# A change to a kernel

A Trainium2 kernel in raw Bass. Each change is traced through the code before it is run; then its result is given, and at the end why.

## The inputs

From the reference program:

~~~python
kernel_name = 'mk_prb_d1_jaxref_r8_b2efb3'
~~~

The reference program's inputs, by name, type and shape:

~~~text
L0_attn_x: float32 [8, 1024, 128]
L0_attn_ln_w: float32 [128]
L0_attn_ln_b: float32 [128]
L0_attn_W_in: float32 [772, 128]
L0_attn_conv_w: float32 [512, 4]
L0_attn_conv_b: float32 [512]
L0_attn_dt_bias: float32 [4]
L0_attn_A_log: float32 [4]
L0_attn_D: float32 [4]
L0_attn_rms_w: float32 [256]
L0_attn_W_out: float32 [128, 256]
L0_ffn_kernel_router_DE: float32 [128, 8]
L0_ffn_kernel_gating_EDF: float32 [8, 128, 256]
L0_ffn_kernel_up_EDF: float32 [8, 128, 256]
L0_ffn_kernel_down_EFD: float32 [8, 256, 128]
~~~

## The kernel

This version passes the check below. Parts that the changes do not touch are left out, as marked.

~~~python
from contextlib import ExitStack
import concourse.bass as bass
from concourse import mybir
F32 = mybir.dt.float32
F32R = mybir.dt.float32r
BF16 = mybir.dt.bfloat16
I32 = mybir.dt.int32
ALU = mybir.AluOpType
ACT = mybir.ActivationFunctionType
AX = mybir.AxisListType.X
P = 128
NB, SEQ, D = 8, 1024, 128
NT = NB * SEQ // P
NH, HD = 4, 64
DI = NH * HD
NS = 128
CONV = DI + 2 * NS
TAPS = 4
PADW = 4
SW = SEQ + PADW
GT = 512
GC = GT // P
NG = NB * SEQ // GT
SC = SEQ // P
NCT = CONV // P
NAT = NCT + DI // P
XT0, BT, CT, ZT0 = 0, 2, 3, 4
ORDER = (BT, CT, XT0, XT0 + 1, ZT0, ZT0 + 1)
HALO = TAPS - 1
E, F = 8, 256
K = 2
ROUTE = E + NH
PS = 2 * P
MP = K * NT * P // PS + E
ROW = D + 4
R = 4
TURN0, TURN1 = 2, MP // R
EPS = 1e-5
EXP_FLOOR = -104.0
MASKED = -1.0e30
def program(nc, x, ln_w, ln_b, w_in_t, w_dt, conv_w, conv_b, dt_bias, a_log, d_skip, rms_w, w_out_t,
            router, gate_w, up_w, down_w, out):
    ctx = ExitStack()
    with ctx:
        def sb(name, shape, dt=F32):
            return ctx.enter_context(nc.sbuf_tensor(name, shape, dt))
        def sem(name):
            return ctx.enter_context(nc.semaphore(name))
        bank = [ctx.enter_context(nc.psum_tensor(f"bank{i}", [P, 512], F32)) for i in range(8)]
        slots_d = nc.dram_tensor("slots_d", (MP * PS, ROW), F32, kind="Internal").ap()
        moe_d = nc.dram_tensor("moe_d", (K * NT * P, D), F32, kind="Internal").ap()
        cs_d = nc.dram_tensor("cs_d", (2, NT * NH * P), F32, kind="Internal").ap()
        ncs_d = nc.dram_tensor("ncs_d", (2 * NH, NT, P), F32, kind="Internal").ap()
# ... lines 54 to 91 left out
        l_sb = sb("l_sb", [P, 2, NH * P])
        m_sb = sb("m_sb", [P, 2, NH * P])
        xdt = sb("xdt", [P, 2, DI])
        xde = sb("xde", [P, 2, DI])
# ... lines 96 to 111 left out
        route_sb = raw[:, 2064:2064 + NT * ROUTE].rearrange("p (t c) -> p t c", c=ROUTE)
        xn2 = [m_sb[:, u, :] for u in range(2)]
        xt_g = [l_sb[:, u, :] for u in range(2)]
        te = [v.rearrange("p (t e) -> p t e", e=E) for v in
              [act[:, 3072 + i * 512:3072 + (i + 1) * 512] for i in range(6)]
              + [m_sb[:, 0, :], m_sb[:, 1, :], xde[:, :, :].rearrange("p a n -> p (a n)")]]
        th = [act[:, i * 256:(i + 1) * 256].rearrange("p (t h) -> p t h", h=NH) for i in range(6)]
        tv = [small[:, i * NT:(i + 1) * NT] for i in range(10)]
# ... lines 120 to 130 left out
        ddr0 = raw[:, 1440:1440 + 2 * NH * P // 2]
        ym = [raw[:, r * 2 * D:(r + 1) * 2 * D] for r in range(R)]
        ht = [raw[:, (2 * R + u * 4) * P:(2 * R + u * 4 + 4) * P] for u in range(2)]
        gu_raw = [raw[:, i * 1024:(i + 1) * 1024] for i in range(3)] + [act[:, 0:1024]]
        gu_hi, gu_lo = xw_hi[:, 0:E * 2 * F], xw_lo[:, 0:E * 2 * F]
# ... lines 136 to 162 left out
        (dd_done, l_done, front_done, b_done, m_done, xdt_done, xde_done, mid_done, yo_done, y_done, keep_done,
         state_done, yt_done, skip_done, gate_done, sq_done, o_done, o_kept, row_done, xn_done) = (sem(n) for n in (
            "dd_done", "l_done", "front_done", "b_done", "m_done", "xdt_done", "xde_done", "mid_done", "yo_done",
            "y_done", "keep_done", "state_done", "yt_done", "skip_done", "gate_done", "sq_done", "o_done", "o_kept",
            "row_done", "xn_done"))
        (xt_done, xts_done, gu_done, silu_m, h_done, ht_done, hts_done, id_done, out_done, ym_done) = (
            sem(n) for n in ("xt_done", "xts_done", "gu_done", "silu_m", "h_done", "ht_done", "hts_done", "id_done",
                             "out_done", "ym_done"))
        gu_hi_done, gu_lo_done, xhi_done = sem("gu_hi_done"), sem("gu_lo_done"), sem("xhi_done")
        ms_done, rms_sq, rms_done, resid_done, place_free, moe_sum, total_done = (sem(n) for n in (
            "ms_done", "rms_sq", "rms_done", "resid_done", "place_free", "moe_sum", "total_done"))
        def by_head(t):
            return t.rearrange("p (h c) -> p h c", h=NH)
        def tile_ix(nn):
            return bass.ds(nn, 1)
        def per_head(t, nn):
            return t[:, tile_ix(nn), :].rearrange("p a h -> p (a h)").unsqueeze(2).broadcast_to([P, NH, HD])
        block = ctx.enter_context(nc.Block())
        def over_sequences(eng, body):
            body(0)
            with eng.Fori(1, NB - 1) as b:
                body(b)
            body(NB - 1)
        def over_pairs(eng, stages, beside=()):
            def turn(m, checked):
                for r in range(R):
                    for fn, lag in stages:
                        if not checked or 0 <= m * R + r - lag < MP:
                            fn(m + (r - lag) // R, (r - lag) % R)
                    if not checked:
                        for fn in beside:
                            fn(m - TURN0, r)
            lags = [lag for _, lag in stages]
            assert (TURN1 - TURN0) * R == NT and 0 <= min(lags) and max(lags) <= R
            for m in range(TURN0):
                turn(m, True)
            with eng.Fori(TURN0, TURN1) as m:
                turn(m, False)
            for m in range(TURN1, -(-(MP + max(lags)) // R)):
                turn(m, True)
        def is_first(m):
            return isinstance(m, int) and m <= 0
        def is_last(b):
            return isinstance(b, int) and b == NB - 1
        def group_act(g):
            return act[:, (g % 2) * NAT * GT:(g % 2 + 1) * NAT * GT].rearrange("p (t n) -> p t n", n=GT)
        def in_group(j):
            return slice((j % GC) * P, (j % GC + 1) * P)
        @block.sync
        def _(sp):
# ... lines 213 to 235 left out
            def dd_loads(b):
                for i in range(SC // 2):
                    if not (is_first(b) and i < 2):
                        sp.wait_ge(dd_done, b * SC + 2 * i - 2)
                    n = b * SC + 2 * i
                    sp.dma_start(dd_l[0:8, i % 2, :, :].bitcast(F32), ncs_d[:, bass.ds(n, 2), :])\
                        .then_inc(ld_dd[i % 2], 16)
                    sp.dma_start(dd_r[8:10, i % 2, :].bitcast(F32), cs_d[:, bass.ds(n * NH * P, 2 * NH * P)])\
                        .then_inc(ld_dd[i % 2], 16)
            over_sequences(sp, dd_loads)
            def gate_up_load(dst, e, n, signal):
                for g, w in enumerate((gate_w, up_w)):
                    sp.dma_start(dst.rearrange("p (e g f) -> p e g f", e=n, g=2)[:, :, g, :],
                                 w[e:e + n].rearrange("e d f -> d e f")).then_inc(signal, 16)
# ... lines 250 to 258 left out
            def slot_load(m, r):
                if not is_first(m):
                    sp.wait_ge(id_done, (m - 1) * R + r + 1)
                sp.dma_start(rows[:, r, :, :], slots_d[bass.ds((m * R + r) * PS, PS), :]
                             .rearrange("(p c) v -> p c v", c=2)).then_inc(ld_slot[r], 16)
            def load_again(m, r):
                sp.wait_ge(place_free, m * R + r + 1)
                sp.dma_start(x_again[r], x[:, tile_ix(m * R + r), :].rearrange("p a d -> p (a d)"))\
                    .then_inc(ld_again[r], 16)
# ... lines 268 to 283 left out
        def _(pool):
            n = [0]
            def chain(ins):
                n[0] += 1
                ins.then_inc(pool_chain, 1)
                pool.wait_ge(pool_chain, n[0])
# ... lines 290 to 317 left out
            def inputs_to_end(nn, u):
                pool.wait_ge(xdt_done, nn + 1)
                nc.gpsimd.tensor_tensor(by_head(xde[:, u, :]), by_head(xdt[:, u, :]), per_head(e_end, nn),
                                        ALU.mult).then_inc(xde_done, 1)
            def prepare_rows(b, j):
                nn, r = b * SC + j, j % R
                if not (is_first(b) and j < R):
                    pool.wait_ge(slots_done, 1)
                    pool.wait_ge(scat[r], 16 * K * (b * 2 + j // R))
# ... lines 327 to 329 left out
                                      slot_i[:, tile_ix(nn), :].rearrange("p a k -> p (a k)")).then_inc(row_done, 1)
                pool.wait_ge(xn_done, nn + 1)
                pool.sem_inc(scatters, 1)
                nc.gpsimd.tensor_copy(rows[:, r, 1, 0:D], rows[:, r, 0, 0:D]).then_inc(row_done, 1)
                pool.wait_ge(row_done, 3 * (nn + 1))
                pool.sem_inc(scatters, 1)
            def scatter(r, c):
                nc.gpsimd.indirect_dma_start(
                    out=slots_d, out_offset=bass.IndirectOffsetOnAxis(ap=slot_st[:, r, c:c + 1], axis=0),
                    in_=rows[:, r, c, :], in_offset=None).then_inc(scat[r], 16)
            def sequence(b):
                for j in range(SC):
                    nn = b * SC + j
                    if j:
                        pool.wait_ge(state_done, nn)
                        nc.gpsimd.tensor_tensor(by_head(state_k[:, :]), by_head(state[:, :]),
                                                per_head(e_tot, nn), ALU.mult).then_inc(keep_done, 1)
                    prepare_rows(b, j)
                    scatter(j % R, 0)
                    if not (is_last(b) and j == SC - 1):
                        inputs_to_end(nn + 1, (j + 1) % 2)
                    scatter(j % R, 1)
            inputs_to_end(0, 0)
            over_sequences(pool, sequence)
            def moe_scatter(m, r):
                pool.wait_ge(id_done, m * R + r + 1)
                pool.wait_ge(ym_done, m * R + r + 1)
                pool.sem_inc(scatters, 1)
                for c in range(2):
                    nc.gpsimd.indirect_dma_start(
                        out=moe_d, out_offset=bass.IndirectOffsetOnAxis(ap=slot_st[:, r, c:c + 1], axis=0),
                        in_=ym[r][:, c * D:(c + 1) * D], in_offset=None,
                        bounds_check=K * NT * P - 1, oob_is_err=False).then_inc(st_moe[r], 16)
            over_pairs(pool, [(moe_scatter, 0)])
            for k in range(7):
                pool.wait_ge(ld_sum[k], 32)
                nc.gpsimd.tensor_tensor(y_ch[k % 4][0], y_ch[k % 4][0], y_ch[k % 4][1], ALU.add).then_inc(moe_sum, 1)
        @block.scalar
        def _(act_e):
            A = nc.scalar.activation
            n = [0]
            def chain(ins):
                n[0] += 1
                ins.then_inc(act_chain, 1)
                act_e.wait_ge(act_chain, n[0])
            act_e.wait_ge(var_done, 1)
            A(t_b, t_a, ACT.Sqrt).then_inc(sq_r1, 1)
            act_e.wait_ge(q_done, 1)
            A(sq2, q_in, ACT.Sqrt).then_inc(sq_q, 1)
            act_e.wait_ge(ld_w, 16 * 12)
            A(a_pos, alog_in, ACT.Exp).then_inc(a_exp, 1)
            act_e.wait_ge(w_ln_done, 1)
            A(w_hi[:, :], w_ln, ACT.Copy).then_inc(w_hi_done, 1)
            for i in range(2):
                A(wo_sb[:, i, :], wo_raw[:, i, :], ACT.Copy, scale=rms_c[:, i:i + 1]).then_inc(w_hi_done, 1)
            def group(it):
                for u in range(2):
                    g = it * 2 + u
                    act_e.wait_ge(a_tp, g + 1)
                    if not is_first(it):
                        act_e.wait_ge(a_rt, g - 1)
                        act_e.wait_ge(a_lo, g - 1)
                    A(xt_g[u], bank[u][:, :], ACT.Copy).then_inc(a_xt, 1)
                    act_e.wait_ge(sq_q, 1)
                    act_e.wait_ge(a_xt, g + 1)
                    A(xw_hi[:, bass.ds(it * SW + PADW + u * GT, GT)], xt_g[u], ACT.Copy).then_inc(a_hi, 1)
            group(0)
            with act_e.Fori(1, NB) as it:
                group(it)
            act_e.wait_ge(dabs, 1)
            A(th[2], th[1], ACT.Exp, scale=-1.0).then_inc(dexp, 1)
            act_e.wait_ge(cs_copied, 2)
            A(e_cs[:, :, :], cs_sb[:, :, :], ACT.Exp).then_inc(e_done, 1)
            A(e_tot[:, :, :], th[5], ACT.Exp).then_inc(e_done, 1)
            act_e.wait_ge(dsub_done, 1)
            A(e_end[:, :, :], th[3], ACT.Exp).then_inc(e_done, 1)
            def keep_proj(g6, i, par):
                act_e.wait_ge(proj_ps, g6 + i + 1)
                t = ORDER[i]
                A(proj[:, t, HALO:] if t < NCT else group_act(par)[:, t, :], bank[0][:, :], ACT.Identity,
                  bias=proj_b[:, t:t + 1]).then_inc(proj_done, 1)
            def tap0(g6, i, par):
                act_e.wait_ge(proj_done, g6 + i + 1)
                t = ORDER[i]
                A(group_act(par)[:, t, :], proj[:, t, HALO:], ACT.Identity, bias=cb_c[:, t:t + 1],
                  scale=taps[:, t, HALO:]).then_inc(tap0_done, 1)
            def halo(g, par):
                src = proj[:, :, GT:] if par else xw_hi[:, 0:HALO].bitcast(F32).unsqueeze(1).broadcast_to([P, NCT, HALO])
                A(proj[:, :, 0:HALO], src, ACT.Copy).then_inc(halo_done, 1)
                act_e.wait_ge(halo_done, g + 1)
            def silu(g, par):
                act_e.wait_ge(taps_done, (g + 1) * NCT * HALO)
                act_e.wait_ge(proj_done, (g + 1) * NAT)
                conv, gate = (act[:, (par * NAT + t) * GT:(par * NAT + t + n) * GT]
                              for t, n in ((0, NCT), (NCT, NAT - NCT)))
                A(conv, conv, ACT.Silu).then_inc(silu_done, 1)
                A(gate, gate, ACT.Silu).then_inc(gate_silu, 1)
            def decays(nn, u):
                act_e.wait_ge(dd_done, nn + 1)
                A(l_sb[:, u, :], bank[2][:, :], ACT.Exp).then_inc(l_done, 1)
            act_e.wait_ge(e_done, 3)
            halo(0, 0)
            for i in range(NAT):
                keep_proj(0, i, 0)
                if i < NCT:
                    tap0(0, i, 0)
            act_e.wait_ge(gap_done, 1)
            A(te[3], te[1], ACT.Exp).then_inc(gap_exp, 1)
            act_e.wait_ge(top2_done, 1)
            A(tv[4], tv[3], ACT.Exp).then_inc(top2_exp, 1)
            silu(0, 0)
            decays(0, 0)
            act_e.wait_ge(dp_done, 1)
            A(tv[7], tv[6], ACT.Exp).then_inc(dp_exp, 1)
            act_e.wait_ge(norm_done, 2)
            act_e.wait_ge(st_zero, 16 * 8)
            act_e.wait_ge(slots_done, 1)
            def row(nn, r, uses):
                act_e.wait_ge(norm_done, 2)
                if uses is not None:
                    act_e.wait_ge(scat[r], 16 * K * uses)
                t = tile_ix(nn)
                A(rows[:, r, 0, 0:D], x_sb[:, t, :].rearrange("p a d -> p (a d)"), ACT.Identity,
                  bias=nmr1[:, t], scale=r1[:, t]).then_inc(xn_done, 1)
            def keep_out(nn):
                act_e.wait_ge(norm_done, 2)
                act_e.wait_ge(o_done, nn + 1)
                act_e.wait_ge(xn_done, nn + 1)
                A(x_sb[:, tile_ix(nn), :].rearrange("p a d -> p (a d)"), bank[7][:, 0:D], ACT.Copy)
                A(ssq[:, tile_ix(nn)], bank[7][:, D:D + 1], ACT.Copy).then_inc(o_kept, 1)
            def square(nn, u):
                act_e.wait_ge(gate_done, nn + 1)
                A(sq[:, u, :], yg[:, u, :], ACT.Square).then_inc(sq_done, 1)
            def sequence(b):
                first, last = is_first(b), is_last(b)
                for j in range(SC):
                    nn, q, g = b * SC + j, j % GC, j // GC
                    more = not (last and g == 1)
                    nxt, g6 = b * 2 + g + 1, (b * 2 + g + 1) * NAT
                    if not (first and j < 4):
                        keep_out(nn - 4)
                    if not (last and j == SC - 1):
                        decays(nn + 1, (j + 1) % 2)
                    row(nn, j % R, None if first and j < R else b * 2 + j // R)
                    if more and q == 0:
                        halo(nxt, 1 - g)
                    if more and q < 3:
                        keep_proj(g6, 2 * q, 1 - g)
                    if more and q == 0:
                        tap0(g6, 0, 1 - g)
                    if more and q == 3:
                        silu(nxt, 1 - g)
                    if not (first and j < 2):
                        square(nn - 2, j % 2)
                    if more and q == 1:
                        tap0(g6, 2, 1 - g)
                    if more and q < 3:
                        keep_proj(g6, 2 * q + 1, 1 - g)
                    if more and q < 2:
                        tap0(g6, 2 * q + 1, 1 - g)
                    if last and g == 1 and q:
                        weights_high(q - 1)
            def weights_high(i):
                if i < 3:
                    act_e.wait_ge(ld_moe_w, 32)
                else:
                    act_e.wait_ge(ld_moe_w2, 48)
                A(gu_hi[:, i * 1024:(i + 1) * 1024], gu_raw[i], ACT.Copy).then_inc(gu_hi_done, 1)
            over_sequences(act_e, sequence)
            weights_high(3)
            keep_out(NT - 4)
            keep_out(NT - 3)
            for n_ in (NT - 2, NT - 1):
                square(n_, n_ % 2)
            for n_ in (NT - 2, NT - 1):
                keep_out(n_)
            act_e.wait_ge(ms_done, 1)
            A(t_b, t_a, ACT.Sqrt).then_inc(rms_sq, 1)
            def silu_pair(m, r):
                act_e.wait_ge(gu_done, m * R + r + 1)
                for c in range(2):
                    a = A(l_sb[:, r % 2, c * F:(c + 1) * F], bank[2 + 2 * (r % 2) + c][:, 0:F], ACT.Silu)
                a.then_inc(silu_m, 1)
            def hidden_keep(m, r):
                act_e.wait_ge(ht_done, m * R + r + 1)
                A(ht[r % 2], bank[6 + r % 2][:, :], ACT.Copy).then_inc(hts_done, 1)
            def y_keep(m, r):
                if isinstance(m, int) and m * R + r == MP - 1:
                    act_e.wait_ge(id_done, MP)
                act_e.wait_ge(out_done, m * R + r + 1)
                A(ym[r], bank[1][:, 0:2 * D], ACT.Copy).then_inc(ym_done, 1)
            def residual(m, r):
                act_e.wait_ge(rms_done, 1)
                act_e.wait_ge(ld_again[r], 16 * (m + 1))
                t = tile_ix(m * R + r)
                A(x_again[r], x_again[r], ACT.Identity, bias=nmr1[:, t], scale=r12[:, t]).then_inc(resid_done, 1)
            over_pairs(act_e, [(y_keep, 4), (silu_pair, 1), (hidden_keep, 2)], [residual])
        @block.tensor
        def _(pe):
            mm = nc.tensor.matmul
            def turn_x(it, u):
                g = it * 2 + u
                if not is_first(it):
                    pe.wait_ge(a_xt, g - 1)
                pe.wait_ge(a_xn, g * 4 + 4)
                for i in range(4):
                    tp = nc.tensor.transpose(bank[u][:, i * P:(i + 1) * P], xn2[u][:, i * P:(i + 1) * P], ident[:, :])
                tp.then_inc(a_tp, 1)
            def route(it, u):
                g = it * 2 + u
                pe.wait_ge(a_xt, g + 1)
                if not is_first(it):
                    pe.wait_ge(a_rs, g - 1)
                for i in range(4):
                    rt = mm(bank[4 + u][:, i * ROUTE:(i + 1) * ROUTE], xt_g[u][:, i * P:(i + 1) * P], rdt_w[:, :],
                            start=True, stop=True)
                rt.then_inc(a_rt, 1)
            pe.wait_ge(consts, 2)
            turn_x(0, 0)
            turn_x(0, 1)
            pe.wait_ge(lnb_done, 1)
            mm(bank[7][:, 0:NH], lnb_b[:, :], wdt_sb[:, :], start=True, stop=True)
            for t in range(NAT):
                c = slice(DI + t * P, DI + (t + 1) * P) if t < NCT else slice((t - NCT) * P, (t - NCT + 1) * P)
                m = mm(bank[7][:, NH + t:NH + t + 1], w_raw[:, c], lnb_c, start=True, stop=True)
            m.then_inc(dtb_ps, 1)
            pe.wait_ge(wdt_done, 1)
            route(0, 0)
            with pe.Fori(1, NB) as it:
                turn_x(it, 0)
                route(it - 1, 1)
                turn_x(it, 1)
                route(it, 0)
            route(NB - 1, 1)
            pe.wait_ge(adt_done, 1)
            adt = th[4].rearrange("p t h -> p (t h)")
            mm(bank[7][:, 0:256], upper[:, :], adt, start=True, stop=True)
            mm(bank[7][:, 256:512], ones[:, :], adt, start=True, stop=True).then_inc(cs_ps, 1)
            pe.wait_ge(cs_copied, 2)
            csf = cs_sb[:, :, :].rearrange("p t h -> p (t h)")
            nc.tensor.transpose(bank[6][:, 0:P], csf[:, 0:P], ident[:, :])
            nc.tensor.transpose(bank[6][:, P:2 * P], csf[:, P:2 * P], ident[:, :]).then_inc(csT_ps, 1)
            pe.wait_ge(wdve_done, 1)
            pe.wait_ge(w_hi_done, 3)
            for done in (a_hi, a_xt, a_rs):
                pe.wait_ge(done, NG)
            pe.wait_ge(a_lo, NG)
            def project(b, half, g6, i):
                if not (isinstance(g6, int) and g6 + i < 1):
                    pe.wait_ge(proj_done, g6 + i)
                t = ORDER[i]
                c = slice(DI + t * P, DI + (t + 1) * P) if t < NCT else slice((t - NCT) * P, (t - NCT + 1) * P)
                for a, (w, v) in enumerate(((w_hi, xw_hi), (w_hi, xw_lo), (w_lo, xw_hi))):
                    m = mm(bank[0][:, :], w[:, c], v[:, bass.ds(b * SW + PADW + half * GT, GT)], start=(a == 0),
                           stop=(a == 2))
                m.then_inc(proj_ps, 1)
            def exponents(b, j):
                nn, pr, o = b * SC + j, (j // 2) % 2, j % 2
                pe.wait_ge(ld_dd[pr], 32 * (b * 2 + j // 4 + 1))
                if not (is_first(b) and j < 1):
                    pe.wait_ge(l_done, nn)
                mm(bank[2][:, :], dd_l[:, pr, o, :], dd_r[:, pr, o * NH * P:(o + 1) * NH * P], start=True, stop=False)
                mm(bank[2][:, :], ident_b[:, :], mask_b[:, :].unsqueeze(1).broadcast_to([P, NH, P]),
                   start=False, stop=True).then_inc(dd_done, 1)
            def front(b, j):
                if j % GC == 0:
                    pe.wait_ge(silu_done, b * 2 + j // GC + 1)
                ab, cs, fb = group_act(j // GC), in_group(j), bank[3 + j % 2]
                mm(fb[:, 0:P], ab[:, BT, cs], ab[:, CT, cs], start=True, stop=True)
                for i, t in enumerate((XT0, XT0 + 1, BT)):
                    tp = nc.tensor.transpose(fb[:, (i + 1) * P:(i + 2) * P], ab[:, t, cs], ident[:, :])
                tp.then_inc(front_done, 1)
            def middle(b, j):
                nn, u = b * SC + j, j % 2
                if is_first(b) and j < 1:
                    pe.wait_ge(m_done, 1)
                else:
                    pe.wait_ge(y_done, nn)
                pe.wait_ge(xde_done, nn + 1)
                for h in range(NH):
                    mm(bank[5][:, h * HD:(h + 1) * HD], m_sb[:, u, h * P:(h + 1) * P],
                       xdt[:, u, h * HD:(h + 1) * HD], start=True, stop=True)
                if j:
                    mm(bank[5][:, DI:2 * DI], group_act(j // GC)[:, CT, in_group(j)], state[:, :], start=True, stop=True)
                mm(bank[6][:, 0:DI], b_sb[:, u, :], xde[:, u, :], start=True, stop=True).then_inc(mid_done, 1)
            def turn_y(nn, u, early):
                pe.wait_ge(y_done, nn + 1)
                if not early:
                    pe.wait_ge(skip_done, nn)
                for c in range(2):
                    tp = nc.tensor.transpose(bank[1][:, c * P:(c + 1) * P], y_sb[:, u, c * P:(c + 1) * P], ident[:, :])
                tp.then_inc(yt_done, 1)
            def project_out(nn, u, early):
                pe.wait_ge(sq_done, nn + 1)
                if not early:
                    pe.wait_ge(o_kept, nn)
                for c in range(2):
                    mm(bank[7][:, 0:D], yg[:, u, c * P:(c + 1) * P], wo_sb[:, c, :], start=(c == 0), stop=(c == 1))
                for c in range(2):
                    m = mm(bank[7][:, D:D + 1], sq[:, u, c * P:(c + 1) * P], ones[:, 0:1], start=(c == 0),
                           stop=(c == 1))
                m.then_inc(o_done, 1)
            pe.wait_ge(e_done, 2)
            pe.wait_ge(csp_done, 4)
            for i in range(NAT):
                project(0, 0, 0, i)
            pe.wait_ge(oh_done, 1)
            ohf = oh_b.rearrange("p t e -> p (t e)")
            mm(bank[4][:, :], strict_b[:, :], ohf, start=True, stop=True)
            mm(bank[5][:, :], ones_b[:, :], ohf, start=True, stop=True).then_inc(rank_ps, 1)
            exponents(0, 0)
            front(0, 0)
            pe.wait_ge(slots_done, 1)
            def sequence(b):
                first, last = is_first(b), is_last(b)
                for j in range(SC):
                    nn, q, g = b * SC + j, j % GC, j // GC
                    ahead = not (last and j == SC - 1)
                    more = not (last and g == 1) and q < 3
                    nxt = (b if g == 0 else b + 1), 1 - g, (b * 2 + g + 1) * NAT
                    if ahead:
                        exponents(b, j + 1)
                    if ahead and q < 3:
                        front(b, j + 1)
                    if more:
                        project(*nxt, 2 * q)
                    if not (first and j < 3):
                        project_out(nn - 3, (j - 3) % 2, first and j < 4)
                    middle(b, j)
                    if not (first and j < 1):
                        turn_y(nn - 1, (j - 1) % 2, first and j < 2)
                    if more:
                        project(*nxt, 2 * q + 1)
                    if ahead and q == 3:
                        front(b, j + 1)
            over_sequences(pe, sequence)
            project_out(NT - 3, (NT - 3) % 2, False)
            turn_y(NT - 1, (NT - 1) % 2, False)
            project_out(NT - 2, (NT - 2) % 2, False)
            project_out(NT - 1, (NT - 1) % 2, False)
            pe.wait_ge(o_kept, NT)
            pe.wait_ge(gu_lo_done, 1)
            pe.wait_ge(eid_done, 1)
            def expert(m, r):
                return pe.value_load(eid[0:1, bass.ds(m * R + r, 1)], min_val=0, max_val=E - 1)
            def gate_up(m, r):
                ex = expert(m, r)
                pe.wait_ge(xts_done, m * R + r + 1)
                for c in range(2):
                    for a, (xs, w) in enumerate(((x_hi, gu_hi), (x_hi, gu_lo), (x_lo, gu_hi))):
                        gu = mm(bank[2 + 2 * (r % 2) + c][:, :], xs[:, r % 2, c * P:(c + 1) * P],
                                w[:, bass.ds(ex * (2 * F), 2 * F)], start=(a == 0), stop=(a == 2))
                gu.then_inc(gu_done, 1)
            def turn_x(m, r):
                pe.wait_ge(ld_slot[r], 16 * (m + 1))
                for c in range(2):
                    tp = nc.tensor.transpose(bank[0][:, c * P:(c + 1) * P], rows[:, r, c, 0:D], ident[:, :])
                tp.then_inc(xt_done, 1)
            def turn_h(m, r):
                pe.wait_ge(h_done, m * R + r + 1)
                for i in range(4):
                    tp = nc.tensor.transpose(bank[6 + r % 2][:, i * P:(i + 1) * P], m_sb[:, r % 2, i * P:(i + 1) * P],
                                             ident[:, :])
                tp.then_inc(ht_done, 1)
            def down(m, r):
                ex = expert(m, r)
                pe.wait_ge(hts_done, m * R + r + 1)
                if not (is_first(m) and r < 1):
                    pe.wait_ge(ym_done, m * R + r)
                for c in range(2):
                    for f in range(2):
                        o = mm(bank[1][:, c * D:(c + 1) * D], ht[r % 2][:, (2 * c + f) * P:(2 * c + f + 1) * P],
                               dn_sb[:, bass.ds(ex * (2 * D) + f * D, D)], start=(f == 0), stop=(f == 1))
                o.then_inc(out_done, 1)
            over_pairs(pe, [(gate_up, 1), (turn_x, 0), (turn_h, 2), (down, 3)])
        @block.vector
        def _(dve):
            V = nc.vector
            n = [0]
            def chain(ins):
                n[0] += 1
                ins.then_inc(dve_chain, 1)
                dve.wait_ge(dve_chain, n[0])
            for t in (xw_hi, xw_lo):
                V.memset(t[:, :].rearrange("p (b s) -> p b s", b=NB)[:, :, 0:PADW].bitcast(F32), 0.0)
            V.memset(dd_l[:, :, :, :].bitcast(F32), 1.0)
            for t in range(NT):
                if t % 8 == 0:
                    dve.wait_ge(ld_x[t // 8], 16)
                st = V.bn_stats(stats[:, t, :], x_sb[:, t, :])
            chain(st)
            me, mo, ve, vo = (stats[:, :, i] for i in (1, 4, 2, 5))
            chain(V.tensor_tensor(mean, me, mo, ALU.add))
            chain(V.tensor_scalar(nm, mean, -0.5, None, ALU.mult))
            chain(V.tensor_tensor(t_a, me, mo, ALU.subtract))
            chain(V.tensor_tensor(t_a, t_a, t_a, ALU.mult))
            chain(V.tensor_tensor(var, ve, vo, ALU.add))
            chain(V.scalar_tensor_tensor(out=var, in0=t_a, scalar=float(D // 4), in1=var, op0=ALU.mult, op1=ALU.add))
            chain(V.tensor_scalar(var, var, 1.0 / D, None, ALU.mult))
            V.tensor_scalar(t_a, var, EPS, None, ALU.add).then_inc(var_done, 1)
            dve.wait_ge(sq_r1, 1)
            chain(V.reciprocal(r1, t_b))
            chain(V.tensor_tensor(t_b, r1, r1, ALU.mult))
            chain(V.tensor_tensor(t_b, t_b, var, ALU.mult))
            V.tensor_scalar(q_in, t_b, EPS, None, ALU.add).then_inc(q_done, 1)
            dve.wait_ge(sq_q, 1)
            chain(V.reciprocal(r12, sq2))
            V.tensor_tensor(nmr1, nm, r1, ALU.mult).then_inc(norm_done, 1)
            V.tensor_tensor(r12, r12, r1, ALU.mult).then_inc(norm_done, 1)
            dve.wait_ge(norm_done, 2)
            def norm_group(it, u):
                g = it * 2 + u
                if not is_first(it):
                    dve.wait_ge(a_tp, g - 1)
                for i in range(4):
                    t = bass.ds(it * 8 + u * 4 + i, 1)
                    V.tensor_scalar(xn2[u][:, i * P:(i + 1) * P], x_sb[:, t, :].rearrange("p a d -> p (a d)"),
                                    nm[:, t], r12[:, t], ALU.add, ALU.mult).then_inc(a_xn, 1)
            norm_group(0, 0)
            norm_group(0, 1)
            dve.wait_ge(ld_w, 16 * 12)
            chain(V.memset(lnb_b[:, :], 1.0))
            V.tensor_scalar(lnb_b[:, :], lnb_b[:, :], lnb_c, None, ALU.mult).then_inc(lnb_done, 1)
            V.tensor_scalar(rdt_w[:, E:ROUTE], wdt_sb[:, :], lnw_c, None, ALU.mult).then_inc(wdt_done, 1)
            V.tensor_scalar(w_ln, w_raw, lnw_c, None, ALU.mult).then_inc(w_ln_done, 1)
            dve.wait_ge(a_exp, 1)
            chain(V.tensor_scalar(a_neg, a_pos, -1.0, None, ALU.mult))
            dve.wait_ge(dtb_ps, 1)
            V.tensor_copy(proj_b[:, :], bank[7][:, NH:NH + NAT])
            chain(V.tensor_tensor(dtb, dtb_in, bank[7][:, 0:NH], ALU.add))
            dve.wait_ge(w_hi_done, 3)
            chain(V.tensor_tensor(w_lo[:, :], w_ln, w_hi[:, :].bitcast(F32), ALU.subtract))
            dve.wait_ge(consts, 2)
            for i in range(2):
                for a in range(2):
                    last = V.tensor_copy(dd_r[0:8, i, a * NH * P:(a + 1) * NH * P], ddr0[0:8, :])
            last.then_inc(wdve_done, 1)
            V.tensor_copy(rev, rev_i)
            V.tensor_copy(iota_f, iota_r)
            V.tensor_copy(meta[:, :, 0, 0], tokid)
            chain(V.tensor_copy(meta[:, :, 1, 0], tokid))
            chain(V.tensor_scalar(meta[:, :, 1, 0], meta[:, :, 1, 0], float(NT * P), None, ALU.add))
            def low_part(it, u):
                g = it * 2 + u
                dve.wait_ge(a_hi, g + 1)
                c = bass.ds(it * SW + PADW + u * GT, GT)
                V.tensor_tensor(xw_lo[:, c], xt_g[u], xw_hi[:, c].bitcast(F32), ALU.subtract).then_inc(a_lo, 1)
                dve.wait_ge(a_rt, g + 1)
                V.tensor_copy(route_sb[:, bass.ds(g * 4, 4), :],
                              bank[4 + u][:, 0:4 * ROUTE].rearrange("p (t c) -> p t c", c=ROUTE)).then_inc(a_rs, 1)
            with dve.Fori(1, NB) as it:
                for u in range(2):
                    norm_group(it, u)
                    low_part(it - 1, u)
            low_part(NB - 1, 0)
            low_part(NB - 1, 1)
            dve.wait_ge(a_rs, NG)
            def over_tok(c):
                return c.unsqueeze(1).broadcast_to([P, NT, NH])
            chain(V.tensor_tensor(th[0], route_sb[:, :, E:ROUTE], over_tok(dtb), ALU.add))
            V.scalar_tensor_tensor(out=th[1], in0=th[0], scalar=-1.0, in1=th[0], op0=ALU.mult, op1=ALU.max)\
                .then_inc(dabs, 1)
            dve.wait_ge(dexp, 1)
            chain(V.tensor_scalar(th[3], th[2], 2.0, None, ALU.add))
            chain(V.reciprocal(th[3], th[3]))
            chain(V.tensor_tensor(th[2], th[2], th[3], ALU.mult))
            chain(V.tensor_tensor(th[3], th[2], th[2], ALU.mult))
            chain(V.tensor_scalar(th[5], th[3], 1.0 / 17, None, ALU.mult))
            for c in (15, 13, 11, 9, 7, 5, 3):
                chain(V.scalar_tensor_tensor(out=th[5], in0=th[5], scalar=1.0 / c, in1=th[3], op0=ALU.add,
                                             op1=ALU.mult))
            chain(V.scalar_tensor_tensor(out=th[5], in0=th[5], scalar=1.0, in1=th[2], op0=ALU.add, op1=ALU.mult))
            chain(V.tensor_scalar(th[0], th[0], 0.0, None, ALU.max))
            chain(V.scalar_tensor_tensor(out=dts[:, :, :], in0=th[5], scalar=2.0, in1=th[0], op0=ALU.mult,
                                         op1=ALU.add))
            V.tensor_tensor(th[4], dts[:, :, :], over_tok(a_neg), ALU.mult).then_inc(adt_done, 1)
            dve.wait_ge(cs_ps, 1)
            V.tensor_copy(cs_sb[:, :, :], bank[7][:, 0:256].rearrange("p (t h) -> p t h", h=NH))\
                .then_inc(cs_copied, 1)
            V.tensor_copy(th[5], bank[7][:, 256:512].rearrange("p (t h) -> p t h", h=NH)).then_inc(cs_copied, 1)
            dve.wait_ge(cs_copied, 2)
            chain(V.tensor_tensor(th[3], th[5], cs_sb[:, :, :], ALU.subtract))
            V.tensor_scalar(th[3], th[3], 0.0, None, ALU.min).then_inc(dsub_done, 1)
            dve.wait_ge(csT_ps, 1)
            tp = bank[6][:, 0:2 * P].rearrange("p (k l) -> p k l", k=2)
            hi, lo, nhi, nlo = (csp[:, i, :, :] for i in range(4))
            V.tensor_copy(hi, tp).then_inc(csp_done, 1)
            dve.wait_ge(csp_done, 1)
            V.tensor_tensor(lo, tp, hi.bitcast(F32), ALU.subtract).then_inc(csp_done, 1)
            dve.wait_ge(csp_done, 2)
            V.tensor_scalar(nhi, hi.bitcast(F32), -1.0, None, ALU.mult).then_inc(csp_done, 1)
            V.tensor_scalar(nlo, lo.bitcast(F32), -1.0, None, ALU.mult).then_inc(csp_done, 1)
            def other_taps(g, par, lo, hi):
                for n_ in range(lo, hi):
                    i, k = divmod(n_, HALO)
                    t = ORDER[i]
                    if k:
                        dve.wait_ge(taps_done, g * NCT * HALO + n_)
                    else:
                        dve.wait_ge(tap0_done, g * NCT + i + 1)
                    V.scalar_tensor_tensor(out=group_act(par)[:, t, :], in0=proj[:, t, k:k + GT],
                                           scalar=taps[:, t, k:k + 1], in1=group_act(par)[:, t, :],
                                           op0=ALU.mult, op1=ALU.add).then_inc(taps_done, 1)
            def over_e(c):
                return c.unsqueeze(2).broadcast_to([P, NT, E])
            def over_t(c):
                return c.unsqueeze(1).broadcast_to([P, NT, E])
            lg, gap, pick, ex, oh0, gap2, oh1, pos, cnt = te
            chain(V.tensor_tensor(lg, route_sb[:, :, 0:E], over_e(sq2), ALU.mult))
            chain(V.tensor_reduce(tv[0], lg, AX, ALU.max))
            chain(V.tensor_tensor(gap, lg, over_e(tv[0]), ALU.subtract))
            V.tensor_scalar(gap, gap, EXP_FLOOR, None, ALU.max).then_inc(gap_done, 1)
            dve.wait_ge(gap_done, 1)
            chain(V.scalar_tensor_tensor(out=pick, in0=gap, scalar=0.0, in1=over_t(rev), op0=ALU.is_ge,
                                         op1=ALU.mult))
            chain(V.tensor_reduce(tv[1], pick, AX, ALU.max))
            chain(V.tensor_tensor(oh0, pick, over_e(tv[1]), ALU.is_equal))
            chain(V.scalar_tensor_tensor(out=gap2, in0=oh0, scalar=-1.0e4, in1=gap, op0=ALU.mult, op1=ALU.add))
            V.tensor_reduce(tv[3], gap2, AX, ALU.max).then_inc(top2_done, 1)
            dve.wait_ge(top2_done, 1)
            chain(V.tensor_tensor(pick, gap2, over_e(tv[3]), ALU.is_equal))
            chain(V.tensor_tensor(pick, pick, over_t(rev), ALU.mult))
            chain(V.tensor_reduce(tv[1], pick, AX, ALU.max))
            chain(V.tensor_tensor(oh1, pick, over_e(tv[1]), ALU.is_equal))
            V.tensor_tensor(oh_b, oh0, oh1, ALU.add).then_inc(oh_done, 1)
            other_taps(0, 0, 0, NCT * HALO)
            dve.wait_ge(gap_exp, 1)
            chain(V.tensor_reduce(tv[0], ex, AX, ALU.add))
            chain(V.reciprocal(tv[5], tv[0]))
            dve.wait_ge(top2_exp, 1)
            chain(V.tensor_tensor(tv[6], tv[4], tv[5], ALU.mult))
            V.tensor_tensor(tv[6], tv[6], tv[5], ALU.subtract).then_inc(dp_done, 1)
            dve.wait_ge(rank_ps, 1)
            chain(V.tensor_copy(cnt, bank[5][:, :].rearrange("p (t e) -> p t e", e=E)))
            src, spare = cnt, [lg, gap2]
            step, turn = 1, 0
            while step < NT:
                dst = spare[turn % 2]
                V.tensor_copy(dst[:, 0:step, :], src[:, 0:step, :])
                chain(V.tensor_tensor(dst[:, step:, :], src[:, step:, :], src[:, 0:NT - step, :], ALU.add))
                src, step, turn = dst, 2 * step, turn + 1
            incl = src
            chain(V.tensor_tensor(pos, incl, bank[4][:, :].rearrange("p (t e) -> p t e", e=E), ALU.add))
            chain(V.tensor_tensor(pos, pos, cnt, ALU.subtract))
            chain(V.tensor_scalar(cnt_i, incl[:, NT - 1, :], float(PS - 1), None, ALU.add))
            chain(V.tensor_scalar(cnt_i, cnt_i, PS.bit_length() - 1, None, ALU.arith_shift_right))
            chain(V.tensor_copy(ntl, cnt_i))
            chain(V.memset(base, 0.0))
            for e in range(1, E):
                chain(V.tensor_tensor(base[:, e:e + 1], base[:, e - 1:e], ntl[:, e - 1:e], ALU.add))
            chain(V.tensor_scalar(base_s, base, float(PS), None, ALU.mult))
            chain(V.tensor_tensor(pos, pos, over_t(base_s), ALU.add))
            for c, oh in enumerate((oh0, oh1)):
                chain(V.tensor_tensor(pick, oh, pos, ALU.mult))
                chain(V.tensor_reduce(tv[8], pick, AX, ALU.add))
                chain(V.tensor_copy(slot_i[:, :, c], tv[8]))
            dve.wait_ge(dp_exp, 1)
# ... lines 887 to 891 left out
            def by_token(b, j, fill):
                nn, u = b * SC + j, j % 2
                fb = bank[3 + u]
                dve.wait_ge(front_done, nn + 1)
                V.tensor_tensor(by_head(xdt[:, u, :]), by_head(fb[:, P:P + DI]), per_head(dts, nn),
                                ALU.mult).then_inc(xdt_done, 1)
                V.tensor_copy(b_sb[:, u, :], fb[:, 3 * P:4 * P]).then_inc(b_done, 1)
                fill()
                dve.wait_ge(l_done, nn + 1)
                V.tensor_tensor(m_sb[:, u, :].rearrange("p (h l) -> p h l", h=NH),
                                l_sb[:, u, :].rearrange("p (h l) -> p h l", h=NH),
                                fb[:, 0:P].unsqueeze(1).broadcast_to([P, NH, P]), ALU.mult).then_inc(m_done, 1)
            def outputs(b, j):
                nn, u, later = b * SC + j, j % 2, b * (SC - 1) + j
                dve.wait_ge(mid_done, nn + 1)
                if j:
                    if not (is_first(b) and j == 1):
                        dve.wait_ge(y_done, nn)
                    V.tensor_tensor(by_head(yo_sb[:, :]), by_head(bank[5][:, DI:2 * DI]), per_head(e_cs, nn),
# ... lines 911 to 918 left out
            def pair_experts():
                chain(V.memset(eid_f[0:1, :], 0.0))
                for e in range(1, E):
                    chain(V.scalar_tensor_tensor(out=eid_f[0:1, :], in0=iota_f[0:1, :], scalar=base[0:1, e:e + 1],
                                                 in1=eid_f[0:1, :], op0=ALU.is_ge, op1=ALU.add))
                V.tensor_copy(eid[:, :], eid_f[0:1, :]).then_inc(eid_done, 1)
            def skip(nn, j):
                ab, cs = group_act(j // GC), in_group(j)
                dve.wait_ge(yt_done, nn + 1)
                if not (isinstance(nn, int) and nn < 1):
                    dve.wait_ge(gate_done, nn)
                for c in range(2):
                    sk = V.scalar_tensor_tensor(out=yd_sb[:, c * P:(c + 1) * P], in0=ab[:, XT0 + c, cs],
                                                scalar=ds_c[:, c:c + 1], in1=bank[1][:, c * P:(c + 1) * P],
                                                op0=ALU.mult, op1=ALU.add)
                sk.then_inc(skip_done, 1)
            def gate(nn, j, group):
                ab, cs, u = group_act(j // GC), in_group(j), j % 2
                dve.wait_ge(skip_done, nn + 1)
                if j % GC == 0:
                    dve.wait_ge(gate_silu, group + 1)
                V.tensor_tensor(yg[:, u, :].rearrange("p (c l) -> p c l", c=2),
                                yd_sb[:, :].rearrange("p (c l) -> p c l", c=2), ab[:, ZT0:ZT0 + 2, cs],
                                ALU.mult).then_inc(gate_done, 1)
            FILL = (((0, 0), (0, 0), (0, 1), (1, 4)),
# ... lines 944 to 947 left out
            def sequence(b):
                first, last = is_first(b), is_last(b)
                for j in range(SC):
                    nn, q, g = b * SC + j, j % GC, j // GC
                    def fill(place):
                        if not (last and g == 1):
                            other_taps(b * 2 + g + 1, 1 - g, *FILL[q][place])
# ... lines 955 to 971 left out
            def weights_low(i):
                dve.wait_ge(gu_hi_done, i + 1)
                c = slice(i * 1024, (i + 1) * 1024)
                w = V.tensor_tensor(gu_lo[:, c], gu_raw[i], gu_hi[:, c].bitcast(F32), ALU.subtract)
                if i == 3:
                    w.then_inc(gu_lo_done, 1)
# ... lines 978 to 990 left out
            def x_keep(m, r):
                dve.wait_ge(xt_done, m * R + r + 1)
                V.tensor_copy(x_hi[:, r % 2, :], bank[0][:, 0:PS]).then_inc(xhi_done, 1)
                dve.wait_ge(xhi_done, m * R + r + 1)
                V.tensor_tensor(x_lo[:, r % 2, :], bank[0][:, 0:PS], x_hi[:, r % 2, :].bitcast(F32), ALU.subtract)\
                    .then_inc(xts_done, 1)
            def destination(m, r):
                if not is_first(m):
                    dve.wait_ge(st_moe[r], 16 * 2 * m)
                V.tensor_copy(slot_st[:, r, :], rows[:, r, :, D]).then_inc(id_done, 1)
            def hidden(m, r):
                dve.wait_ge(silu_m, m * R + r + 1)
                for c in range(2):
                    h = V.scalar_tensor_tensor(out=m_sb[:, r % 2, c * F:(c + 1) * F],
                                               in0=l_sb[:, r % 2, c * F:(c + 1) * F],
                                               scalar=rows[:, r, c, D + 1:D + 2],
                                               in1=bank[2 + 2 * (r % 2) + c][:, F:2 * F], op0=ALU.mult, op1=ALU.mult)
                h.then_inc(h_done, 1)
            def residual(m, r):
                dve.wait_ge(resid_done, m * R + r + 1)
                t = tile_ix(m * R + r)
                xt = x_sb[:, t, :].rearrange("p a d -> p (a d)")
                V.scalar_tensor_tensor(out=xt, in0=xt, scalar=var[:, t], in1=x_again[r], op0=ALU.mult, op1=ALU.add)\
                    .then_inc(place_free, 1)
# ... lines 1015 to 1024 left out
def kernel(**inputs):
# ... lines 1026 to 1051 left out
    for name, v in arrays.items():
        v = np.ascontiguousarray(v)
        feeds[f"in_{name}"] = v
        args.append(nc.dram_tensor(f"in_{name}", v.shape, mybir.dt.from_np(v.dtype), kind="ExternalInput").ap())
    args.append(nc.dram_tensor("out_0", (P, NT, D), F32, kind="ExternalOutput").ap())
# ... lines 1057 to 1061 left out
~~~

## The check

Each version is built for the chip and then run in the instruction-level simulator with its race detector on. The run must end, and the outputs must be finite and agree with the reference within bounds. A version can fail by a data race, a semaphore race, a deadlock, NaN or inf, wrong values, a read of memory that it has not written, or a refusal by the build. The simulator fills memory that was never written with NaN and refuses most reads of bytes that still belong to an earlier tile.

## Change 1, to the kernel above

~~~diff
--- before.py
+++ after.py
@@ -512,12 +512,12 @@
                 a.then_inc(silu_m, 1)
             def hidden_keep(m, r):
                 act_e.wait_ge(ht_done, m * R + r + 1)
-                A(ht[r % 2], bank[6 + r % 2][:, :], ACT.Copy).then_inc(hts_done, 1)
+                A(ht[r % 2], bank[6][:, :], ACT.Copy).then_inc(hts_done, 1)
             def y_keep(m, r):
                 if isinstance(m, int) and m * R + r == MP - 1:
                     act_e.wait_ge(id_done, MP)
                 act_e.wait_ge(out_done, m * R + r + 1)
-                A(ym[r], bank[1][:, 0:2 * D], ACT.Copy).then_inc(ym_done, 1)
+                A(ym[r], bank[1 + 6 * (r % 2)][:, 0:2 * D], ACT.Copy).then_inc(ym_done, 1)
             def residual(m, r):
                 act_e.wait_ge(rms_done, 1)
                 act_e.wait_ge(ld_again[r], 16 * (m + 1))
@@ -687,18 +687,20 @@
                 tp.then_inc(xt_done, 1)
             def turn_h(m, r):
                 pe.wait_ge(h_done, m * R + r + 1)
+                if not (is_first(m) and r < 1):
+                    pe.wait_ge(hts_done, m * R + r)
                 for i in range(4):
-                    tp = nc.tensor.transpose(bank[6 + r % 2][:, i * P:(i + 1) * P], m_sb[:, r % 2, i * P:(i + 1) * P],
+                    tp = nc.tensor.transpose(bank[6][:, i * P:(i + 1) * P], m_sb[:, r % 2, i * P:(i + 1) * P],
                                              ident[:, :])
                 tp.then_inc(ht_done, 1)
             def down(m, r):
                 ex = expert(m, r)
                 pe.wait_ge(hts_done, m * R + r + 1)
-                if not (is_first(m) and r < 1):
-                    pe.wait_ge(ym_done, m * R + r)
+                if not (is_first(m) and r < 2):
+                    pe.wait_ge(ym_done, m * R + r - 1)
                 for c in range(2):
                     for f in range(2):
-                        o = mm(bank[1][:, c * D:(c + 1) * D], ht[r % 2][:, (2 * c + f) * P:(2 * c + f + 1) * P],
+                        o = mm(bank[1 + 6 * (r % 2)][:, c * D:(c + 1) * D], ht[r % 2][:, (2 * c + f) * P:(2 * c + f + 1) * P],
                                dn_sb[:, bass.ds(ex * (2 * D) + f * D, D)], start=(f == 0), stop=(f == 1))
                 o.then_inc(out_done, 1)
             over_pairs(pe, [(gate_up, 1), (turn_x, 0), (turn_h, 2), (down, 3)])
~~~

### Trace

1. Hunks, in order.
- `hidden_keep` (ScalarE): reads `bank[6]` for every pair instead of `bank[6 + r % 2]`. It touches `ht[r % 2]`, `ht_done`, `hts_done`.
- `y_keep` (ScalarE): reads `bank[1 + 6 * (r % 2)]`, so bank 1 for even r and bank 7 for odd r. It touches `ym[r]`, `out_done`, `ym_done`.
- `turn_h` (TensorE): gains `wait_ge(hts_done, m * R + r)` except on the first pair, and transposes into `bank[6]` only.
- `down` (TensorE): the `ym_done` wait becomes `m * R + r - 1`, skipped for the first two pairs. Output goes to bank 1 or 7.

2. Indices. NT = 64, MP = 2·64·128/256 + 8 = 72, TURN1 = 18, and (18 − 2)·4 = 64 satisfies the assert. Let p = m·R + r and s = p + lag. R = 4, so r % 2 = p % 2. A stage is called as `fn(m + (r - lag) // R, (r - lag) % R)`, with p < 0 and p ≥ 72 skipped in checked turns.
- PE at step s: `gate_up(s-1)`, `turn_x(s)`, `turn_h(s-2)`, `down(s-3)`.
- ScalarE at step s: `y_keep(s-4)`, `silu_pair(s-1)`, `hidden_keep(s-2)`, `residual`.

3. Is `is_first` true only where intended? It needs an int m ≤ 0. Negative m gives p < 0, which is skipped. Inside the `Fori` m is symbolic. So `turn_h` skips its wait for p = 0 only, and `down` for p = 0 and 1 only. Pair 4 arrives as `turn_h(1, 0)` and waits `hts_done` ≥ 4.

4. Can `turn_h(p)` overwrite bank 6 while `hidden_keep(p-1)` still reads it? `hidden_keep(q)` raises `hts_done` to q + 1 on the copy itself. `turn_h(p)` waits ≥ p, which is the completion of `hidden_keep(p-1)`. Values: p = 1 waits 1, p = 37 waits 37, p = 71 waits 71. In the other direction `hidden_keep(p)` waits `ht_done` ≥ p + 1, raised by the last transpose. The Trainium skill, "TensorE: Matmul & The Clock Gate", states that matmuls complete in program order, so that increment covers all four. Pair 0 wrote bank 6 without this wait before the change too.

5. Can `down(p)` overwrite its bank while `y_keep` reads it? The last reader of the same bank is `y_keep(p-2)`, which raises `ym_done` to p − 1, exactly the new wait. p = 2 (bank 1) waits 1, p = 3 (bank 7) waits 2, p = 71 (bank 7) waits 70. `y_keep(p-1)` may overlap but reads the other bank. `y_keep(p)` still waits `out_done` ≥ p + 1 and picks the bank by the same parity.

6. Is bank 7 free for `down(1)`? Its earlier reader is `keep_out`, closed by `pe.wait_ge(o_kept, NT)` before the pair loop. `turn_h` no longer writes there. Banks 0 and 2 to 5 keep their users. With `start=(f == 0)`, c = 0 finishes both matmuls before c = 1 clears the bank's bits; the Trainium skill, "PSUM — Partial Sum Buffer", says that clearing leaves the data. Columns 0:256 are fully written before `y_keep` reads 0:2·D.

7. Does `ht[p % 2]` lose its guard? `hidden_keep(p)` overwrites what `down(p-2)` read. `down(p-2)` is issued at step p + 1 and `turn_h(p)` at step p + 2. With in-order matmul completion, `ht_done` ≥ p + 1 implies `down(p-2)` finished.

8. Does `ym[r]` lose its guard through the weaker wait? `y_keep(p)` overwrites what `moe_scatter(p-4)` sent. VectorE's `destination(m, r)` waits `st_moe[r]` ≥ 32m, the end of the scatter of pair p − 4, then raises `id_done` to p + 1. `y_keep` waits on `id_done` directly only for p = 71. For other p the order must come through VectorE program order: `y_keep(p)` ← `out_done` p + 1, from `down(p)`, before which PE at step p + 3 ran `turn_h(p+1)` ← `h_done` p + 2, from `hidden(p+1)`. The VectorE stage lags are left out (lines 1015 to 1024) and are not guessed at. No link of this chain is `ym_done`.

9. The dropped edge was `y_keep(p-1)` → `down(p)`. For `y_keep(p)` it gave the completion of `y_keep(p-1)`, which reads the other bank and writes another `ym[r]`. For PE it meant that work from step p + 4 followed `y_keep(p-1)`. Now `turn_h(p+2)` at step p + 4 waits on `hidden_keep(p+1)`, issued at ScalarE step p + 3 after `y_keep(p-1)`. `gate_up(p+3)` and `turn_x(p+4)` precede that wait, but they touch banks 0 and 2 to 5, `rows` and `x_hi`/`x_lo`, which `y_keep` never uses.

10. Deadlock? `turn_h(p)` at PE step p + 2 needs `hidden_keep(p-1)` at ScalarE step p + 1. That is preceded by `y_keep(p-3)` (needs `down(p-3)`, PE step p) and `silu_pair(p)` (needs `gate_up(p)`, PE step p + 1), and itself needs `turn_h(p-1)` at PE step p + 1. All are earlier on PE. `down(p-1)` waited for the same `hts_done` value in that step already. The `ym_done` wait only loosens. Each of `ht_done`, `hts_done`, `out_done` and `ym_done` keeps a single incrementing engine, and their increment totals stay at 72.

11. Weighing. Both reused banks are closed by printed waits, and the operands remain fp32 PSUM for ScalarE and TensorE. The riskiest new access is the transpose into the single `bank[6]`, closed by `pe.wait_ge(hts_done, m * R + r)`. Next is `down` into bank 7, closed by `ym_done` ≥ p − 1 and `o_kept`. The residual risk is the `ym` reuse of step 8, which rests partly on omitted lines. The version should pass.

Verdict before the run: it passes the check (chance of passing: 88 in 100).

### Result

The version passed the check. It also gave the right result on a Trainium2 chip.

## Why change 1 passed

A near version failed with a data race:

~~~text
PsumBankConflict: PSUM bank conflict (core 0): PE WRITE(bank1) and the earlier Activation READ(bank1) both use PSUM bank 1, partitions 0-31, and nothing orders them: the earlier instruction is Activation instruction #587 and engine PE is only synchronized with Activation instructions through #586.
Prior Instruction I-2014 : ACT Activation wait:S[out_done]>=1 out=[dt.float32@raw_set:[[3072, 128], [1, 256]]] in=[dt.float32@bank1_set:[[512, 128], [1, 256]], 0, 1, 0] func=ActivationFunctionType.Copy  update:S[ym_done]++1
[cut]
~~~

From that version to this one:

~~~diff
--- before.py
+++ after.py
@@ -513,10 +513,10 @@
             def hidden_keep(m, r):
                 act_e.wait_ge(ht_done, m * R + r + 1)
-                A(ht[r % 2], bank[6 + r % 2][:, :], ACT.Copy).then_inc(hts_done, 1)
+                A(ht[r % 2], bank[6][:, :], ACT.Copy).then_inc(hts_done, 1)
             def y_keep(m, r):
                 if isinstance(m, int) and m * R + r == MP - 1:
                     act_e.wait_ge(id_done, MP)
                 act_e.wait_ge(out_done, m * R + r + 1)
-                A(ym[r], bank[1][:, r % 2 * 2 * D:(r % 2 + 1) * 2 * D], ACT.Copy).then_inc(ym_done, 1)
+                A(ym[r], bank[1 + 6 * (r % 2)][:, 0:2 * D], ACT.Copy).then_inc(ym_done, 1)
             def residual(m, r):
                 act_e.wait_ge(rms_done, 1)
@@ -688,6 +688,8 @@
             def turn_h(m, r):
                 pe.wait_ge(h_done, m * R + r + 1)
+                if not (is_first(m) and r < 1):
+                    pe.wait_ge(hts_done, m * R + r)
                 for i in range(4):
-                    tp = nc.tensor.transpose(bank[6 + r % 2][:, i * P:(i + 1) * P], m_sb[:, r % 2, i * P:(i + 1) * P],
+                    tp = nc.tensor.transpose(bank[6][:, i * P:(i + 1) * P], m_sb[:, r % 2, i * P:(i + 1) * P],
                                              ident[:, :])
                 tp.then_inc(ht_done, 1)
@@ -699,5 +701,5 @@
                 for c in range(2):
                     for f in range(2):
-                        o = mm(bank[1][:, (r % 2 * 2 + c) * D:(r % 2 * 2 + c + 1) * D], ht[r % 2][:, (2 * c + f) * P:(2 * c + f + 1) * P],
+                        o = mm(bank[1 + 6 * (r % 2)][:, c * D:(c + 1) * D], ht[r % 2][:, (2 * c + f) * P:(2 * c + f + 1) * P],
                                dn_sb[:, bass.ds(ex * (2 * D) + f * D, D)], start=(f == 0), stop=(f == 1))
                 o.then_inc(out_done, 1)
~~~

The riskiest place is the loosened wait in `down`, `pe.wait_ge(ym_done, m * R + r - 1)`, skipped for pairs 0 and 1. It lets `down(p)` run while `y_keep(p-1)` still reads PSUM. That is safe only because both index `bank[1 + 6 * (r % 2)]`: neighbouring pairs use banks 1 and 7, and the wait covers `y_keep(p-2)`, the last reader of the same bank.

The near version alternated columns 0:256 and 256:512 inside `bank[1]`. Its message names I-2014, the read of 256 columns of bank 1 that waits on `out_done` ≥ 1, which is `y_keep(0)`, against an unordered TensorE write, which is `down(1)`: no other pair stage writes bank 1, and `down(2)` already waits for `ym_done` ≥ 1. The deciding rule is in the Trainium skill, "PSUM — Partial Sum Buffer": two engines in one bank and quadrant collide even at different columns. The message agrees. The near version on a chip: not run. The kernel before the change also used `bank[1]` alone, protected by `pe.wait_ge(ym_done, m * R + r)`.

Freeing bank 7 puts every `turn_h` into `bank[6]`. `pe.wait_ge(hts_done, m * R + r)` orders `turn_h(p)` after `hidden_keep(p-1)`; `down(p-2)` only waits for `hts_done` ≥ p − 1. The version without that wait: not run.

The trace in hindsight. Step 5 decided it: `y_keep(p-1)` may overlap `down(p)` but reads the other bank, the property the near version lacked. Step 4 closed bank 6. Step 10 is true of the value and the step, but leaves out the order within the step, in "`down(p-1)` waited for the same `hts_done` value in that step already": at step p + 2 `down(p-1)` comes after `turn_h(p)` in the stage list, so the value p is the same but the new wait is met first and is not redundant. Step 11 ranked the write of `down` into bank 7 second, while the near run faulted between `down` and `y_keep`, in bank 1. Step 8 rested on left-out VectorE stage lags; the pass with the race detector on settles that doubt for the simulator's run.

To carry over. When a wait on a PSUM reader is loosened by one trip to double-buffer a matmul output, check that the two buffers are different banks, not two column ranges of one bank and quadrant. Then check that the stage that gave up a bank waits for its previous reader.
